# A change to a kernel

A Trainium2 kernel in raw Bass. Each change is traced through the code before it is run; then its result is given, and at the end why.

## The inputs

From the reference program:

~~~python
kernel_name = 'mk_conv_attn_hybrid_d2_conv_nhwc512_r4_b99737'
~~~

The reference program's inputs, by name, type and shape:

~~~text
x: float32 [8, 16, 16, 128]
L0_conv_Wf: float32 [128, 16]
L0_conv_bf: float32 [16]
L0_conv_Wg: float32 [128, 16]
L0_conv_bg: float32 [16]
L0_conv_Wh: float32 [128, 16]
L0_conv_bh: float32 [16]
L0_conv_Wv: float32 [16, 128]
L0_conv_bv: float32 [128]
L0_conv_gamma: float32 []
L1_attn_theta_attn: float32 [16]
L1_attn_phi_ffn: float32 [8]
L1_attn_W_comb: float32 [128, 128]
L1_attn_b_comb: float32 [128]
L1_attn_W1: float32 [512, 8]
L1_attn_b1: float32 [512]
L1_attn_W2: float32 [128, 512]
L1_attn_b2: float32 [128]
L1_attn_ln1_g: float32 [128]
L1_attn_ln1_b: float32 [128]
L1_attn_ln2_g: float32 [128]
L1_attn_ln2_b: float32 [128]
L1_ffn_expert_sel: float32 [32, 128]
L1_ffn_keys: float32 [32, 128, 32]
L1_ffn_values: float32 [32, 32, 128]
~~~

## The kernel

This version passes the check below. Parts that the changes do not touch are left out, as marked.

~~~python
from contextlib import ExitStack
import math
import concourse.bass as bass
from concourse import mybir
# ... lines 5 to 10 stand in the diff
P = 128
ROUND = 1.5 * 2.0 ** 23
TWO_PI_HI = 6.28125
# ... lines 14 to 36 stand in the diff
    N = IH * IW
    TB = N // P
    D = Wf.shape[1]
    DK = theta.shape[0]
    H = C // DK
    FF, NQ = W1.shape
    FB = FF // P
    E, _, HE = keys.shape
    EB = E * HE // P
    EPB = P // HE
    assert C == P and D == DK == 16 and TB == 2 and 2 * N == 512 and E * 3 == 96
    xv = x.rearrange("b h w c -> b (h w) c").rearrange("b (t p) c -> b p t c", p=P)
    ov = out.rearrange("b h w c -> b (h w) c").rearrange("b (t p) c -> b p t c", p=P)
    with ExitStack() as es:
        def sb(name, shape, dt=F32):
            return es.enter_context(nc.sbuf_tensor(name, shape, dt))
        def ps(name, dt=F32):
            return es.enter_context(nc.psum_tensor(name, [P, 2048 // (4 if dt == F32 else 2)], dt))
        def sem(name):
            return es.enter_context(nc.semaphore(name))
        s_ident = sem("s_ident")
        s_spread_set = sem("s_spread_set")
# ... lines 59 to 63 left out
        s_whT = sem("s_whT")
        s_wv_ps = sem("s_wv_ps")
# ... lines 66 to 71 stand in the diff
        s_w2T = sem("s_w2T")
        s_selT_ps = sem("s_selT_ps")
        s_selT = sem("s_selT")
        s_phi_step = sem("s_phi_step")
        s_phi_clamp = sem("s_phi_clamp")
        s_phi_cos = sem("s_phi_cos")
        s_w1_step = sem("s_w1_step")
        s_w1_stack = sem("s_w1_stack")
        s_w1T_ps = sem("s_w1T_ps")
        s_w1T = sem("s_w1T")
        s_theta2 = sem("s_theta2")
# ... lines 83 to 99 left out
        s_xr = sem("s_xr")
# ... lines 101 to 112 left out
        s_y_r2 = sem("s_y_r2")
        s_y_clamp = sem("s_y_clamp")
        s_y_cos = sem("s_y_cos")
        s_y_bias = sem("s_y_bias")
        s_scan = sem("s_scan")
        s_p_aug = sem("s_p_aug")
        s_left_h = sem("s_left_h")
        s_left_l = sem("s_left_l")
        s_right = sem("s_right")
        s_LT_ps = sem("s_LT_ps")
# ... lines 123 to 136 left out
        s_z_stats = sem("s_z_stats")
        s_z_mv = sem("s_z_mv")
# ... lines 139 to 145 stand in the diff
        s_q_k1 = sem("s_q_k1")
        s_q_k = sem("s_q_k")
        s_q_r1 = sem("s_q_r1")
        s_q_r2 = sem("s_q_r2")
        s_q_clamp = sem("s_q_clamp")
        s_q_cos = sem("s_q_cos")
# ... lines 152 to 160 left out
        s_z2 = sem("s_z2")
        s_n_stats = sem("s_n_stats")
        s_n_mv = sem("s_n_mv")
# ... lines 164 to 170 stand in the diff
        s_u_mv = sem("s_u_mv")
        s_u_var = sem("s_u_var")
# ... lines 173 to 194 left out
        s_out_ps = sem("s_out_ps")
        s_out_sb = sem("s_out_sb")
# ... lines 197 to 202 stand in the diff
        spread = sb("spread", [3 * E, EB, P], BF16)
        scanmask = sb("scanmask", [P, TB * C])
        minushalf = sb("minushalf", [P, TB])
        wproj = sb("wproj", [P, 2 * D + C])
        wh_sb = sb("wh_sb", [P, D])
        whT_sb = sb("whT_sb", [D, P])
        wv_sb = sb("wv_sb", [D, C])
        bh_sb = sb("bh_sb", [D, 1])
        bh_row = sb("bh_row", [D, P])
        bfg = sb("bfg", [P, 2 * D])
        bv_b = sb("bv_b", [P, C])
        gam = sb("gam", [P, 1])
        rc = sb("rc", [P, C])
        theta_b = sb("theta_b", [P, DK])
        theta2 = sb("theta2", [P, DK])
        phi_b = sb("phi_b", [P, NQ])
        phi_t = sb("phi_t", [P, 6, NQ])
        wc_sb = sb("wc_sb", [P, C])
# ... lines 221 to 227 stand in the diff
        QK = 9 * NQ + 3
        w1_st = sb("w1_st", [P, FB, QK], BF16)
        w1T_sb = sb("w1T_sb", [QK, FF], BF16)
        bc_b = sb("bc_b", [P, C])
        b2_b = sb("b2_b", [P, C])
        g1_b = sb("g1_b", [P, C])
        be1_b = sb("be1_b", [P, C])
        g2_b = sb("g2_b", [P, C])
        be2_b = sb("be2_b", [P, C])
        sel_sb = sb("sel_sb", [E, C])
        selT_sb = sb("selT_sb", [P, E])
        keys_sb = sb("keys_sb", [P, E, HE])
        val_sb = sb("val_sb", [P, EB, C])
        X = sb("X", [P, NB, TB, C])
# ... lines 242 to 255 left out
        T1 = sb("T1", [P, NB, TB, C])
        st = sb("st", [P, 4, NB, TB, 6])
        mv = sb("mv", [P, 4, NB, TB, 2])
        var = sb("var", [P, 4, NB, TB])
        rstd = sb("rstd", [P, 4, NB, TB])
        Y = sb("Y", [P, 2, TB, C])
        YB = sb("YB", [P, 4, TB, C])
        ARG = sb("ARG", [P, 2, 6, TB, C])
        CS = sb("CS", [P, 2, TB, C])
        SC = sb("SC", [P, 2, TB, C])
        PA = sb("PA", [P, 2, TB, H, 32])
        LS = sb("LS", [P, 2, TB, H, 2, 2, DK], F16)
        RS = sb("RS", [P, 2, TB, H, 2, 2, DK], F16)
        LT = sb("LT", [P, H // 2, N], F16)
        RT = sb("RT", [P, 2, H // 2, N], F16)
        EB_ = sb("EB_", [P, H, TB, N])
        CT = sb("CT", [P, 2 * N])
        ard = sb("ard", [P, 2 * H])
        CX = sb("CX", [P, TB, C])
# ... lines 275 to 281 stand in the diff
        QC = sb("QC", [P, NB, TB, NQ])
        QR = sb("QR", [P, NB, TB, NQ])
        QM = sb("QM", [P, NB, TB, NQ])
        QS = sb("QS", [P, NB, TB, QK], BF16)
        QT = sb("QT", [QK, N], BF16)
# ... lines 287 to 293 stand in the diff
        SE = sb("SE", [P, NB, TB, E])
        SG = sb("SG", [P, NB, TB, E + 6])
        V8 = sb("V8", [P, NB, TB, 8])
        R8 = sb("R8", [P, NB, TB, 8])
        SR = sb("SR", [P, NB, TB, E + 6])
        W = sb("W", [P, NB, TB, E])
# ... lines 300 to 306 left out
        attn_ps = ps("attn_ps")
        sc_ps = [ps("sc0_ps"), ps("sc1_ps")]
        ffn_ps = ps("ffn_ps")
        gate_ps = ps("gate_ps")
        wide_ps = ps("wide_ps")
        moe_ps = ps("moe_ps")
        def b16(bank, dt=BF16):
# ... lines 314 to 387 stand in the diff
                    pe.wait_ge(s_t0, b)
                if b == 0:
                    pe.wait_ge(s_wproj_sb, 1)
                for t in range(TB):
                    last = tr(conv_ps[:, t * P:(t + 1) * P], X[:, b, t, :], ident[:, :])
                last.then_inc(s_xT_ps, 1)
            def conv_project(b):
# ... lines 395 to 399 left out
            def conv_stack(b):
# ... lines 401 to 407 left out
            def conv_scores(b):
# ... lines 409 to 413 left out
            def conv_turn(b):
                pe.wait_ge(s_cexp, b + 1)
                for m in range(TB):
                    for t in range(TB):
                        last = tr(conv_ps[:, m * N + t * P:m * N + (t + 1) * P], EA[:, b % 2, t, m * P:(m + 1) * P],
                                  ident[:, :])
                last.then_inc(s_ET_ps, 1)
            def conv_output(b):
                pe.wait_ge(s_ET, b + 1)
                for t in range(TB):
                    for m in range(TB):
# ... lines 425 to 430 stand in the diff
                    pe.wait_ge(s_rc, 1)
                    pe.wait_ge(s_w1T, 1)
# ... lines 433 to 440 left out
                last.then_inc(s_LT_ps, 1)
                if b >= 1:
                    pe.wait_ge(s_prob, H * b)
# ... lines 444 to 448 left out
            def attn_scores(b, h):
# ... lines 450 to 457 left out
            def attn_context(b, g):
# ... lines 459 to 466 left out
            def attn_turn(b):
# ... lines 468 to 473 left out
            def attn_back(b):
# ... lines 475 to 478 left out
            def attn_combine(b):
# ... lines 480 to 483 left out
            def ffn_transpose(b):
# ... lines 485 to 492 left out
            def ffn_hidden(b, half):
# ... lines 494 to 500 left out
            def ffn_output(b):
# ... lines 502 to 507 left out
            def moe_transpose(b):
# ... lines 509 to 516 left out
            def moe_select(b):
# ... lines 518 to 522 left out
            def moe_spread(b):
# ... lines 524 to 528 left out
            def moe_out(b, q):
                pe.wait_ge(s_hw, 4 * b + q + 1)
                for t in range(TB):
                    for i in range(2):
                        k = 2 * q + i
                        last = mm(moe_ps[:, t * C:(t + 1) * C], HWT[:, q % 2, i, t * P:(t + 1) * P], val_sb[:, k, :],
                                  start=(k == 0 and t == 0), stop=(k == EB - 1), skip_group_check=True)
# ... lines 536 to 541 stand in the diff
                    k = 2 * q + i
                    last = mm(gate_ps[:, i * N:(i + 1) * N], keys_sb[:, k * EPB:(k + 1) * EPB, :].rearrange("p e h -> p (e h)"),
# ... lines 544 to 554 left out
            def moe_output(b):
                moe_out(b, 3)
            run_steps({
                "conv_transpose": conv_transpose, "conv_project": conv_project, "conv_stack": conv_stack,
                "conv_scores": conv_scores, "conv_turn": conv_turn, "conv_output": conv_output,
                "attn_transpose": attn_transpose, "attn_scores": attn_scores, "attn_context": attn_context,
                "attn_turn": attn_turn, "attn_back": attn_back, "attn_combine": attn_combine,
                "ffn_transpose": ffn_transpose, "ffn_hidden": ffn_hidden, "ffn_output": ffn_output,
                "moe_transpose": moe_transpose, "moe_select": moe_select, "moe_spread": moe_spread,
                "moe_pair": moe_pair, "moe_output": moe_output,
            })
# ... lines 566 to 585 stand in the diff
            def conv_project(b):
                act.wait_ge(s_fg, b + 1)
                if b >= 2:
                    act.wait_ge(s_O_ps, b - 1)
                v = conv_ps[:, 0:TB * (2 * D + C)].rearrange("p (t k) -> p t k", t=TB)
                copy(HW[:, b % 2], v[:, :, 2 * D:2 * D + C]).then_inc(s_hW, 1)
            def conv_scores(b):
# ... lines 593 to 599 left out
            def proj_cos(b):
                act.wait_ge(s_y_clamp, b + 1)
# ... lines 602 to 607 stand in the diff
                if b >= 1:
                    act.wait_ge(s_ctx_ps, 2 * (b - 1) + h // 4 + 1)
                fn(EB_[:, h, :, :].rearrange("p t n -> p (t n)"), sc_ps[h % 2][:, :], ACT.Exp,
                   scale=1.0 / math.sqrt(DK)).then_inc(s_prob, 1)
            def attn_context(b, g):
                if g == 1:
                    act.wait_ge(s_ctx_ps, 2 * b + 2)
                    copy(CT[:, :], attn_ps[:, :]).then_inc(s_CT, 1)
            def attn_back(b):
                act.wait_ge(s_ctxT_ps, b + 1)
                copy(CXT[:, :], attn_ps[:, 0:N]).then_inc(s_ctxT, 1)
            def ffn_cos(b):
                act.wait_ge(s_q_clamp, b + 1)
                fn(QC[:, b], QA[:, b % 2, 5], ACT.Sin).then_inc(s_q_cos, 1)
            def ffn_hidden(b, half):
# ... lines 623 to 625 left out
                fn(HID[:, 2 * half:2 * half + 2, :].rearrange("p k n -> p (k n)"), ffn_ps[:, :], ACT.Relu).then_inc(s_hid, 1)
            def moe_transpose(b):
                act.wait_ge(s_xtT_ps, b + 1)
                copy(XTT[:, b % 2, :], moe_ps[:, 0:N]).then_inc(s_xtT, 1)
            def moe_select(b):
                act.wait_ge(s_sel_ps, b + 1)
                fn(SE[:, b].rearrange("p t e -> p (t e)"), moe_ps[:, 0:TB * E], ACT.Exp, scale=-1.0).then_inc(s_sel_e, 1)
            def moe_pair(b, q):
                n = 4 * b + q
                act.wait_ge(s_gate_ps, n + 1)
                if n >= 2:
                    act.wait_ge(s_hw, n - 1)
# ... lines 638 to 643 stand in the diff
            })
        @block.vector
        def _(dve):
            V = nc.vector
            def norm_stats(b, src, which, stats, mvs):
# ... lines 649 to 652 left out
                for t in range(TB):
                    last = V.bn_aggr(mv[:, which, b, t, :], st[:, which, b, t, :])
                last.then_inc(mvs, 1)
            def norm_apply(b, dst, src, which, rs, done):
                dve.wait_ge(rs, b + 1)
# ... lines 658 to 663 stand in the diff
            V.tensor_scalar(theta2[:, :], theta_b[:, :], math.pi / 2, None, ALU.add).then_inc(s_theta2, 1)
            V.tensor_scalar(phi_t[:, 0, :], phi_b[:, :], math.pi / 2, None, ALU.add).then_inc(s_phi_step, 1)
            dve.wait_ge(s_phi_step, 1)
            V.tensor_scalar(phi_t[:, 1, :], phi_t[:, 0, :], 0.5 / math.pi, ROUND, ALU.mult, ALU.add).then_inc(s_phi_step, 1)
            dve.wait_ge(s_phi_step, 2)
            V.tensor_scalar(phi_t[:, 2, :], phi_t[:, 1, :], ROUND, None, ALU.subtract).then_inc(s_phi_step, 1)
            dve.wait_ge(s_phi_step, 3)
            V.scalar_tensor_tensor(out=phi_t[:, 3, :], in0=phi_t[:, 2, :], scalar=-TWO_PI_HI, in1=phi_t[:, 0, :],
                                   op0=ALU.mult, op1=ALU.add).then_inc(s_phi_step, 1)
            dve.wait_ge(s_phi_step, 4)
            V.scalar_tensor_tensor(out=phi_t[:, 1, :], in0=phi_t[:, 2, :], scalar=-TWO_PI_LO, in1=phi_t[:, 3, :],
                                   op0=ALU.mult, op1=ALU.add).then_inc(s_phi_step, 1)
            dve.wait_ge(s_phi_step, 5)
            V.tensor_scalar(phi_t[:, 4, :], phi_t[:, 1, :], PI_F32, -PI_F32, ALU.min, ALU.max).then_inc(s_phi_clamp, 1)
# ... lines 678 to 699 stand in the diff
                V.tensor_tensor(FGs[:, b], v[:, :, 0:2 * D], bfg[:, None, :].to_broadcast([P, TB, 2 * D]), ALU.add).then_inc(s_fg, 1)
            def conv_stack(b):
# ... lines 702 to 704 left out
                V.tensor_copy(FGT[:, b % 2, :], b16(conv_ps)[:, 0:2 * N]).then_inc(s_stack, 1)
            def conv_scores(b):
# ... lines 707 to 709 left out
            def conv_turn(b):
# ... lines 711 to 717 left out
                V.tensor_scalar(gden[:, b, :], rden[:, b, :], gam[:, 0:1], None, ALU.mult).then_inc(s_cgain, 1)
            def conv_output(b):
                dve.wait_ge(s_O_ps, b + 1)
                dve.wait_ge(s_xr, b + 1)
                dve.wait_ge(s_cgain, b + 1)
                for t in range(TB):
# ... lines 724 to 729 stand in the diff
            def proj_angle(b):
                if b >= 2:
                    dve.wait_ge(s_y_bias, b - 1)
                norm_apply(b, Y[:, b % 2], T0[:, b], 0, s_y_rstd, s_y)
            def proj_reduce(b):
                dve.wait_ge(s_y_k, b + 1)
                if b >= 2:
                    dve.wait_ge(s_y_clamp, b - 1)
                A = ARG[:, b % 2]
                V.scalar_tensor_tensor(out=A[:, 3], in0=A[:, 2], scalar=-TWO_PI_HI, in1=A[:, 0],
                                       op0=ALU.mult, op1=ALU.add).then_inc(s_y_r1, 1)
# ... lines 741 to 746 stand in the diff
                    dve.wait_ge(s_p_aug, 2 * (b - 1))
                dve.wait_ge(s_const_set, 3)
                V.tensor_tensor_scan(SC[:, b % 2].rearrange("p t c -> p (t c)"), scanmask[:, :],
                                     CS[:, b % 2].rearrange("p t c -> p (t c)"), 1.0, ALU.max, ALU.mult).then_inc(s_scan, 1)
            def proj_split(b):
                dve.wait_ge(s_left_h, b + 1)
                V.tensor_tensor(LS[:, b % 2, :, :, 1].rearrange("p t h j d -> p (t h) j d"),
                                PA[:, b % 2, :, :, None, 0:DK].rearrange("p t h j d -> p (t h) j d").to_broadcast([P, TB * H, 2, DK]),
                                LS[:, b % 2, :, :, 0].rearrange("p t h j d -> p (t h) j d"), ALU.subtract).then_inc(s_left_l, 1)
            def attn_transpose(b):
                dve.wait_ge(s_LT_ps, b + 1)
                if b >= 1:
                    dve.wait_ge(s_score_ps, H * b)
# ... lines 760 to 762 left out
                for i in range(2):
                    q = slice(64 * i, 64 * i + 64)
                    V.tensor_copy(RT[q, i, :, :].rearrange("p j n -> p (j n)"), b16(sc_ps[0], F16)[q, :]).then_inc(s_RT, 1)
            def attn_turn(b):
                dve.wait_ge(s_CTT_ps, b + 1)
                v = attn_ps[:, :].rearrange("p (k d) -> p k d", d=32)
                V.reciprocal(ard[:, :], v[:, :, DK]).then_inc(s_arden, 1)
                dve.wait_ge(s_arden, b + 1)
                V.tensor_tensor(CX[:, :, :].rearrange("p t (h d) -> p (t h) d", d=DK), v[:, :, 0:DK],
                                ard[:, :, None].to_broadcast([P, 2 * H, DK]), ALU.mult).then_inc(s_ctx, 1)
            def attn_combine(b):
                dve.wait_ge(s_comb_ps, b + 1)
                dve.wait_ge(s_y_bias, b + 1)
                V.tensor_tensor(Z[:, b % 2], tb_of(attn_ps[:, 0:TB * C]), YB[:, b % 4], ALU.add).then_inc(s_z, 1)
            def ffn_norm(b):
# ... lines 778 to 785 stand in the diff
                V.scalar_tensor_tensor(out=A[:, 3], in0=A[:, 2], scalar=-TWO_PI_HI, in1=A[:, 0],
                                       op0=ALU.mult, op1=ALU.add).then_inc(s_q_r1, 1)
# ... lines 788 to 793 stand in the diff
                    dve.wait_ge(s_hid_ps, 2 * b)
                V.tensor_copy(QT[:, :], b16(ffn_ps)[0:QK, 0:N]).then_inc(s_qT, 1)
            def ffn_output(b):
                dve.wait_ge(s_ffn_ps, b + 1)
                dve.wait_ge(s_x1_bias, b + 1)
                V.tensor_tensor(Z2[:, b % 2], tb_of(ffn_ps[:, 0:TB * C]), X1B[:, b % 2], ALU.add).then_inc(s_z2, 1)
# ... lines 800 to 808 stand in the diff
                if b >= 2:
                    dve.wait_ge(s_xtT_ps, b - 1)
                norm_apply(b, XTK[:, b % 2], T1[:, b], 3, s_u_rstd, s_xt)
            def moe_select(b):
                dve.wait_ge(s_sel_e, b + 1)
                V.tensor_scalar(SE[:, b], SE[:, b], 1.0, None, ALU.add).then_inc(s_sel_1, 1)
                dve.wait_ge(s_sel_1, b + 1)
                V.reciprocal(SG[:, b, :, 0:E], SE[:, b]).then_inc(s_sel_s, 1)
# ... lines 817 to 820 left out
            def moe_topk(b):
# ... lines 822 to 828 left out
            def moe_spread(b):
# ... lines 830 to 833 left out
            def moe_pair(b, q):
# ... lines 835 to 840 left out
            def moe_output(b):
# ... lines 842 to 855 left out
        def _(pool):
# ... lines 857 to 866 left out
            G.memset(scanmask[:, :].rearrange("p (g d) -> p g d", d=DK)[:, :, 1:2], 1.0).then_inc(s_const_set, 1)
            G.memset(SG[:, :, :, E:E + 6], -1.0).then_inc(s_const_set, 1)
            G.memset(R8[:, :, :, 2:8], -1.0).then_inc(s_const_set, 1)
            G.memset(minushalf[:, :], -0.5).then_inc(s_ones_set, 1)
            G.memset(PA[:, :, :, :, DK:32], 1.0).then_inc(s_ones_set, 1)
            G.memset(QS[:, :, :, 9 * NQ:QK], 1.0).then_inc(s_ones_set, 1)
            G.memset(RT[:, :, :, :], 0.0).then_inc(s_zeroed, 1)
            pool.wait_ge(s_zeroed, 1)
            for i in range(3):
                if i:
                    pool.wait_ge(s_spread_set, i)
                v = spread[i * E:(i + 1) * E, :, :].rearrange("p k (e h) -> p k e h", e=EPB)
# ... lines 879 to 886 stand in the diff
                G.tensor_scalar(var[:, which, b, :], mv[:, which, b, :, 1], EPS, 1.0, ALU.add, ALU.mult).then_inc(vs, 1)
                pool.wait_ge(vs, b + 1)
                G.tensor_tensor(rstd[:, which, b, :], var[:, which, b, :], minushalf[:, :], ALU.pow).then_inc(rs, 1)
            def reduce_angle(b, A, a, k1, k):
                pool.wait_ge(a, b + 1)
                G.tensor_scalar(A[:, 1], A[:, 0], 0.5 / math.pi, ROUND, ALU.mult, ALU.add).then_inc(k1, 1)
                pool.wait_ge(k1, b + 1)
                G.tensor_scalar(A[:, 2], A[:, 1], -ROUND, 1.0, ALU.add, ALU.mult).then_inc(k, 1)
            def conv_transpose(b):
                pool.wait_ge(x_in[b], 16)
                G.tensor_tensor(XR[:, b], X[:, b], rc[:, None, :].to_broadcast([P, TB, C]), ALU.add).then_inc(s_xr, 1)
            def conv_project(b):
# ... lines 899 to 908 left out
                G.tensor_tensor(FGr[:, b].rearrange("p t (s d) -> p t s d", s=2), FGs[:, b].rearrange("p t (s d) -> p t s d", s=2),
                                FGp[:, b % 2, :, :, 0], ALU.subtract).then_inc(s_fg_r, 1)
# ... lines 911 to 914 left out
                G.tensor_tensor(st_f[:, :, 2], three(FGr[:, b], 0), st_f[:, :, 1], ALU.subtract).then_inc(s_fg_l, 1)
                G.tensor_tensor(st_g[:, :, :, 2], three(FGr[:, b], 1), st_g[:, :, :, 1], ALU.subtract).then_inc(s_fg_l, 1)
            def proj_norm(b):
# ... lines 918 to 923 stand in the diff
                                Y[:, b % 2].rearrange("p t (h d) -> p (t h) d", d=DK),
                                theta2[:, None, :].to_broadcast([P, TB * H, DK]), ALU.add).then_inc(s_y_arg, 1)
                reduce_angle(b, ARG[:, b % 2], s_y_arg, s_y_k1, s_y_k)
# ... lines 927 to 937 stand in the diff
                    pool.wait_ge(s_ctx_ps, 2 * (b - 1))
                    pool.wait_ge(s_RT_ps, b - 1)
                q = SC[:, b % 2].rearrange("p t (h d) -> p (t h) d", d=DK)
                c = CS[:, b % 2].rearrange("p t (h d) -> p (t h) d", d=DK)
# ... lines 942 to 974 stand in the diff
                    return src[:, :, None, :].to_broadcast([P, TB, 3, NQ])
                pool.wait_ge(s_q_cos, b + 1)
                G.tensor_copy(v[:, :, 0], three(QC[:, b])).then_inc(s_q_h, 1)
                pool.wait_ge(s_q_h, b + 1)
                G.tensor_tensor(QR[:, b], QC[:, b], v[:, :, 0, 0], ALU.subtract).then_inc(s_q_r, 1)
# ... lines 980 to 982 left out
                G.tensor_tensor(v[:, :, 2], three(QR[:, b]), v[:, :, 1], ALU.subtract).then_inc(s_q_l, 1)
            def norm_second(b):
                if b >= 2:
# ... lines 986 to 996 stand in the diff
                pool.wait_ge(s_rest, b + 1)
                G.tensor_tensor(W[:, b], SG[:, b, :, 0:E], SR[:, b, :, 0:E], ALU.subtract).then_inc(s_w, 1)
# ... lines 999 to 1001 left out
                G.tensor_tensor(WR[:, b], W[:, b], WP[:, b, :, 0, :], ALU.subtract).then_inc(s_w_r, 1)
                pool.wait_ge(s_w_r, b + 1)
                G.tensor_copy(WP[:, b, :, 1, :], WR[:, b]).then_inc(s_w_m, 1)
                pool.wait_ge(s_w_m, b + 1)
# ... lines 1006 to 1013 stand in the diff
        "L0_conv_bv", "L0_conv_gamma", "L1_attn_theta_attn", "L1_attn_phi_ffn", "L1_attn_W_comb", "L1_attn_b_comb",
        "L1_attn_W1", "L1_attn_b1", "L1_attn_W2", "L1_attn_b2", "L1_attn_ln1_g", "L1_attn_ln1_b", "L1_attn_ln2_g",
        "L1_attn_ln2_b", "L1_ffn_expert_sel", "L1_ffn_keys", "L1_ffn_values"]
def kernel(**inputs):
# ... lines 1018 to 1023 left out
    for name in _INS:
        a = _np.ascontiguousarray(inputs[name])
        arrays[f"in_{name}"] = a
        args.append(nc.dram_tensor(f"in_{name}", a.shape, _mybir.dt.from_np(a.dtype), kind="ExternalInput").ap())
    x = inputs["x"]
    args.append(nc.dram_tensor("out_0", x.shape, _mybir.dt.from_np(_np.dtype("float32")), kind="ExternalOutput").ap())
# ... lines 1030 to 1032 left out
~~~

## The check

Each version is built for the chip and then run in the instruction-level simulator with its race detector on. The run must end, and the outputs must be finite and agree with the reference within bounds. A version can fail by a data race, a semaphore race, a deadlock, NaN or inf, wrong values, a read of memory that it has not written, or a refusal by the build. The simulator fills memory that was never written with NaN and refuses most reads of bytes that still belong to an earlier tile.

## Change 1, to the kernel above

~~~diff
--- before.py
+++ after.py
@@ -5,6 +5,7 @@
 F32 = mybir.dt.float32
 BF16 = mybir.dt.bfloat16
 F16 = mybir.dt.float16
+U32 = mybir.dt.uint32
 ALU = mybir.AluOpType
 ACT = mybir.ActivationFunctionType
 AX = mybir.AxisListType
@@ -14,23 +15,20 @@
 TWO_PI_LO = 2.0 * math.pi - TWO_PI_HI
 PI_F32 = 3.1415925
 EPS = 1e-5
-CONV, PROJ, ATTN, FFN, NORM, MOE = 0, 1, 2, 3, 4, 5
-LAST_LAG = MOE
-ORDER = [
-    ("attn_transpose", ATTN, None), ("moe_transpose", MOE, None), ("conv_transpose", CONV, None),
-    ("proj_norm", PROJ, None), ("moe_select", MOE, None), ("attn_scores", ATTN, 0), ("attn_scores", ATTN, 1),
-    ("conv_project", CONV, None), ("ffn_norm", FFN, None), ("attn_scores", ATTN, 2),
-    ("proj_angle", PROJ, None), ("moe_topk", MOE, None), ("attn_scores", ATTN, 3),
-    ("conv_stack", CONV, None), ("attn_context", ATTN, 0), ("ffn_angle", FFN, None), ("norm_second", NORM, None),
-    ("attn_scores", ATTN, 4), ("moe_spread", MOE, None), ("conv_scores", CONV, None),
-    ("moe_pair", MOE, 0), ("proj_reduce", PROJ, None), ("attn_scores", ATTN, 5), ("attn_scores", ATTN, 6),
-    ("moe_pair", MOE, 1), ("conv_turn", CONV, None), ("attn_scores", ATTN, 7),
-    ("ffn_cos", FFN, None), ("proj_cos", PROJ, None),
-    ("moe_pair", MOE, 2), ("attn_context", ATTN, 1), ("ffn_transpose", FFN, None), ("conv_output", CONV, None),
-    ("norm_third", NORM, None), ("proj_split", PROJ, None), ("attn_turn", ATTN, None),
-    ("ffn_hidden", FFN, 0), ("moe_pair", MOE, 3), ("attn_back", ATTN, None), ("ffn_hidden", FFN, 1),
-    ("attn_combine", ATTN, None), ("moe_output", MOE, None), ("ffn_output", FFN, None),
-]
+START = {
+    "conv_transpose": 0.047, "conv_project": 0.163, "conv_stack": 0.302, "conv_scores": 0.442, "conv_turn": 0.581,
+    "conv_output": 0.744,
+    "proj_norm": 1.07, "proj_angle": 1.233, "proj_reduce": 1.488, "proj_cos": 1.651, "proj_split": 1.791,
+    "attn_transpose": 2.0, "attn_scores0": 2.116, "attn_scores1": 2.14, "attn_scores2": 2.209,
+    "attn_scores3": 2.279, "attn_context0": 2.326, "attn_scores4": 2.395, "attn_scores5": 2.512,
+    "attn_scores6": 2.535, "attn_scores7": 2.605, "attn_context1": 2.698, "attn_turn": 2.814, "attn_back": 2.884,
+    "attn_combine": 2.93,
+    "ffn_norm": 3.186, "ffn_angle": 3.349, "ffn_cos": 3.628, "ffn_transpose": 3.721, "ffn_hidden0": 3.837,
+    "ffn_hidden1": 3.907, "ffn_output": 3.977,
+    "norm_second": 4.372, "norm_third": 4.767,
+    "moe_transpose": 5.023, "moe_select": 5.093, "moe_topk": 5.256, "moe_spread": 5.419, "moe_pair0": 5.465,
+    "moe_pair1": 5.558, "moe_pair2": 5.674, "moe_pair3": 5.86, "moe_output": 5.953,
+}
 def build(nc, x, Wf, bf, Wg, bg, Wh, bh, Wv, bv, gamma, theta, phi, W_comb, b_comb, W1, b1, W2, b2,
           ln1_g, ln1_b, ln2_g, ln2_b, expert_sel, keys, values, out):
     NB, IH, IW, C = x.shape
@@ -66,6 +64,7 @@
         s_rc_ps = sem("s_rc_ps")
         s_rc = sem("s_rc")
         s_bh_row = sem("s_bh_row")
+        s_b1T_ps = sem("s_b1T_ps")
         s_wcT_ps = sem("s_wcT_ps")
         s_wcT = sem("s_wcT")
         s_w2T_ps = sem("s_w2T_ps")
@@ -139,7 +138,6 @@
         s_z_var = sem("s_z_var")
         s_z_rstd = sem("s_z_rstd")
         s_z_n = sem("s_z_n")
-        s_z_g = sem("s_z_g")
         s_x1 = sem("s_x1")
         s_x1_bias = sem("s_x1_bias")
         s_q_arg = sem("s_q_arg")
@@ -164,7 +162,6 @@
         s_n_var = sem("s_n_var")
         s_n_rstd = sem("s_n_rstd")
         s_n_n = sem("s_n_n")
-        s_n_g = sem("s_n_g")
         s_t0_bias = sem("s_t0_bias")
         s_t1 = sem("s_t1")
         s_u_stats = sem("s_u_stats")
@@ -197,6 +194,8 @@
         x_in = [sem(f"x_in{b}") for b in range(NB)]
         stored = [sem(f"stored{i}") for i in range(2)]
         w_in = sem("w_in")
+        w2_in = sem("w2_in")
+        w3_in = sem("w3_in")
         ident = sb("ident", [P, P])
         identb = sb("identb", [P, P], BF16)
         identh = sb("identh", [P, P], F16)
@@ -221,7 +220,8 @@
         wcT_sb = sb("wcT_sb", [P, C])
         w2_sb = sb("w2_sb", [P, FF])
         w2T_sb = sb("w2T_sb", [P, FB, C])
-        w1_sb = sb("w1_sb", [P, FB, NQ + 1])
+        w1_sb = sb("w1_sb", [P, FB, NQ])
+        b1_sb = sb("b1_sb", [FB, P])
         w1_c = sb("w1_c", [P, FB, NQ + 1])
         w1_r = sb("w1_r", [P, FB, NQ + 1])
         w1_p = sb("w1_p", [P, FB, 3, NQ + 1], BF16)
@@ -275,7 +275,6 @@
         CXT = sb("CXT", [P, N])
         Z = sb("Z", [P, 2, TB, C])
         ZN = sb("ZN", [P, 2, TB, C])
-        ZG = sb("ZG", [P, 2, TB, C])
         X1 = sb("X1", [P, 2, TB, C])
         X1B = sb("X1B", [P, 2, TB, C])
         QA = sb("QA", [P, 2, 6, TB, NQ])
@@ -287,7 +286,6 @@
         HID = sb("HID", [P, FB, N])
         Z2 = sb("Z2", [P, 2, TB, C])
         NN = sb("NN", [P, 2, TB, C])
-        NG = sb("NG", [P, 2, TB, C])
         T0B = sb("T0B", [P, 2, TB, C])
         XTK = sb("XTK", [P, 2, TB, C])
         XTT = sb("XTT", [P, 2, N])
@@ -314,74 +312,57 @@
             return bank[:, :].bitcast(dt)
         def tb_of(ap):
             return ap.rearrange("p (t c) -> p t c", t=TB)
-        loads = []
         block = es.enter_context(nc.Block())
         @block.sync
         def _(sp):
             sp.dma_start(X[:, 0], xv[0]).then_inc(x_in[0], 16)
-            n = 0
-            def load(dst, src):
+            for dst, src in ((wproj[:, 0:D], Wf), (wproj[:, D:2 * D], Wg), (wh_sb[:, :], Wh), (wv_sb[:, :], Wv),
+                             (bfg[:, 0:D], bf.partition_broadcast(P)), (bfg[:, D:2 * D], bg.partition_broadcast(P))):
                 sp.dma_start(dst, src).then_inc(w_in, 16)
-                loads.append(1)
-            load(wproj[:, 0:D], Wf)
-            load(wproj[:, D:2 * D], Wg)
-            load(wh_sb[:, :], Wh)
-            load(wv_sb[:, :], Wv)
-            load(bh_sb[:, :], bh.rearrange("(d o) -> d o", o=1))
-            load(bfg[:, 0:D], bf.partition_broadcast(P))
-            load(bfg[:, D:2 * D], bg.partition_broadcast(P))
-            load(bv_b[:, :], bv.partition_broadcast(P))
-            load(gam[:, :], gamma.partition_broadcast(P))
-            load(theta_b[:, :], theta.partition_broadcast(P))
-            load(phi_b[:, :], phi.partition_broadcast(P))
-            load(w1_sb[:, :, 0:NQ], W1.rearrange("(k p) q -> p k q", p=P))
-            sp.dma_start(w1_sb[:, :, NQ:NQ + 1], b1.rearrange("(k p o) -> p k o", p=P, o=1),
-                         allow_slow_non_contiguous=True).then_inc(w_in, 16)
-            load(wc_sb[:, :], W_comb)
-            load(w2_sb[:, :], W2)
-            load(sel_sb[:, :], expert_sel)
-            load(bc_b[:, :], b_comb.partition_broadcast(P))
-            load(b2_b[:, :], b2.partition_broadcast(P))
-            load(g1_b[:, :], ln1_g.partition_broadcast(P))
-            load(be1_b[:, :], ln1_b.partition_broadcast(P))
-            load(g2_b[:, :], ln2_g.partition_broadcast(P))
-            load(be2_b[:, :], ln2_b.partition_broadcast(P))
-            for b in range(1, NB):
+            for b in range(1, 3):
                 sp.dma_start(X[:, b], xv[b]).then_inc(x_in[b], 16)
-            load(keys_sb[:, :, :], keys.rearrange("e d h -> d e h"))
-            load(val_sb[:, :, :], values.rearrange("(k e) h v -> (e h) k v", k=EB))
+            for dst, src in ((wc_sb[:, :], W_comb), (w2_sb[:, :], W2), (sel_sb[:, :], expert_sel), (b2_b[:, :], b2.partition_broadcast(P))):
+                sp.dma_start(dst, src).then_inc(w2_in, 16)
+            for b in range(3, NB):
+                sp.dma_start(X[:, b], xv[b]).then_inc(x_in[b], 16)
+            sp.dma_start(val_sb[:, :, :], values.rearrange("(k e) h v -> (e h) k v", k=EB)).then_inc(w3_in, 16)
             for b in range(NB):
                 sp.wait_ge(s_out_sb, b + 1)
                 sp.dma_start(ov[b], OB[:, b % 2]).then_inc(stored[b % 2], 16)
             for i in range(2):
                 sp.wait_ge(stored[i], 16 * (NB // 2))
-        NLOADS = 24
-        W_LOADED = 16 * NLOADS
+        W_LOADED = 16 * 11
+        W2_LOADED = 16 * 11
+        W3_LOADED = 16 * 2
         def run_steps(steps):
-            for k in range(NB + LAST_LAG):
-                for name, lag, arg in ORDER:
-                    b = k - lag
-                    if name in steps and 0 <= b < NB:
-                        steps[name](b) if arg is None else steps[name](b, arg)
+            for _, b, name in sorted((b + at, b, name) for name, at in START.items() for b in range(NB)):
+                step = name.rstrip("0123456789")
+                if name in steps:
+                    steps[name](b)
+                elif step in steps:
+                    steps[step](b, int(name[len(step):]))
         @block.tensor
         def _(pe):
             mm, tr = nc.tensor.matmul, nc.tensor.transpose
             pe.wait_ge(w_in, W_LOADED)
             pe.wait_ge(s_ident, 6)
             tr(conv_ps[0:D, 0:P], wh_sb[:, :], ident[:, :]).then_inc(s_whT_ps, 1)
-            tr(attn_ps[:, 0:P], wc_sb[:, :], ident[:, :]).then_inc(s_wcT_ps, 1)
-            for k in range(FB):
-                last = tr(ffn_ps[:, k * P:(k + 1) * P], w2_sb[:, k * P:(k + 1) * P], ident[:, :])
-            last.then_inc(s_w2T_ps, 1)
-            tr(moe_ps[:, 0:E], sel_sb[:, :], ident[0:E, 0:E]).then_inc(s_selT_ps, 1)
+            pe.wait_ge(s_bh_row, 1)
+            mm(sc_ps[0][:, 0:C], bh_row[:, :], wv_sb[:, :], start=True, stop=True).then_inc(s_rc_ps, 1)
             pe.wait_ge(s_whT, 1)
             mm(conv_ps[:, 0:C], whT_sb[:, :], wv_sb[:, :], start=True, stop=True).then_inc(s_wv_ps, 1)
-            pe.wait_ge(s_bh_row, 1)
-            mm(sc_ps[0][:, 0:C], bh_row[:, :], wv_sb[:, :], start=True, stop=True).then_inc(s_rc_ps, 1)
-            pe.wait_ge(s_w1_stack, 5)
-            for k in range(FB):
-                last = tr(b16(sc_ps[1])[0:QK, k * P:(k + 1) * P], w1_st[:, k, :], identb[:, :])
-            last.then_inc(s_w1T_ps, 1)
+            def turn_weights():
+                pe.wait_ge(w2_in, W2_LOADED)
+                tr(attn_ps[:, 0:P], wc_sb[:, :], ident[:, :]).then_inc(s_wcT_ps, 1)
+                for k in range(FB):
+                    last = tr(ffn_ps[:, k * P:(k + 1) * P], w2_sb[:, k * P:(k + 1) * P], ident[:, :])
+                last.then_inc(s_w2T_ps, 1)
+                tr(moe_ps[:, 0:E], sel_sb[:, :], ident[0:E, 0:E]).then_inc(s_selT_ps, 1)
+                tr(wide_ps[:, 0:FB], b1_sb[:, :], ident[0:FB, 0:FB]).then_inc(s_b1T_ps, 1)
+                pe.wait_ge(s_w1_stack, 5)
+                for k in range(FB):
+                    last = tr(b16(sc_ps[1])[0:QK, k * P:(k + 1) * P], w1_st[:, k, :], identb[:, :])
+                last.then_inc(s_w1T_ps, 1)
             def conv_transpose(b):
                 pe.wait_ge(x_in[b], 16)
                 if b:
@@ -425,6 +406,8 @@
                         last = mm(conv_ps[:, t * C:(t + 1) * C], ETs[:, b % 2, m, t * P:(t + 1) * P],
                                   HW[:, b % 2, m, :], start=(m == 0), stop=(m == TB - 1))
                 last.then_inc(s_O_ps, 1)
+                if b == 0:
+                    turn_weights()
             def attn_transpose(b):
                 if b == 0:
                     pe.wait_ge(s_wcT, 1)
@@ -536,6 +519,10 @@
                 last.then_inc(s_out_ps, 1)
             def moe_pair(b, q):
                 n = 4 * b + q
+                if n == 0:
+                    pe.wait_ge(w3_in, W3_LOADED)
+                    pe.wait_ge(s_spread_set, 3)
+                    pe.wait_ge(s_w1_step, 5)
                 if n:
                     pe.wait_ge(s_relu, n)
                 for i in range(2):
@@ -566,20 +553,32 @@
         @block.scalar
         def _(act):
             copy, fn = nc.scalar.copy, nc.scalar.activation
+            act.dma_start(bh_sb[:, :], bh.rearrange("(d o) -> d o", o=1)).then_inc(w_in, 16)
+            for dst, src in ((bv_b, bv), (gam, gamma), (theta_b, theta), (phi_b, phi)):
+                act.dma_start(dst[:, :], src.partition_broadcast(P)).then_inc(w_in, 16)
+            act.dma_start(w1_sb[:, :, 0:NQ], W1.rearrange("(k p) q -> p k q", p=P)).then_inc(w2_in, 16)
+            act.dma_start(b1_sb[:, :], b1.rearrange("(k p) -> k p", p=P)).then_inc(w2_in, 16)
+            act.dma_start(keys_sb[:, :, :], keys.rearrange("e d h -> d e h")).then_inc(w3_in, 16)
+            for dst, src in ((g1_b, ln1_g), (be1_b, ln1_b), (g2_b, ln2_g), (be2_b, ln2_b), (bc_b, b_comb)):
+                act.dma_start(dst[:, :], src.partition_broadcast(P)).then_inc(w2_in, 16)
             act.wait_ge(s_whT_ps, 1)
             copy(whT_sb[:, :], conv_ps[0:D, 0:P]).then_inc(s_whT, 1)
-            act.wait_ge(s_wcT_ps, 1)
-            copy(wcT_sb[:, :], attn_ps[:, 0:P]).then_inc(s_wcT, 1)
-            act.wait_ge(s_w2T_ps, 1)
-            copy(w2T_sb[:, :, :].rearrange("p k c -> p (k c)"), ffn_ps[:, :]).then_inc(s_w2T, 1)
-            act.wait_ge(s_selT_ps, 1)
-            copy(selT_sb[:, :], moe_ps[:, 0:E]).then_inc(s_selT, 1)
             act.wait_ge(s_wv_ps, 1)
             copy(wproj[:, 2 * D:2 * D + C], conv_ps[:, 0:C]).then_inc(s_wproj_sb, 1)
             act.wait_ge(s_phi_clamp, 1)
             fn(phi_t[:, 5, :], phi_t[:, 4, :], ACT.Sin).then_inc(s_phi_cos, 1)
-            act.wait_ge(s_w1T_ps, 1)
-            copy(w1T_sb[:, :], b16(sc_ps[1])[0:QK, 0:FF]).then_inc(s_w1T, 1)
+            def turn_weights():
+                act.wait_ge(s_wcT_ps, 1)
+                copy(wcT_sb[:, :], attn_ps[:, 0:P]).then_inc(s_wcT, 1)
+                act.wait_ge(s_w2T_ps, 1)
+                copy(w2T_sb[:, :, :].rearrange("p k c -> p (k c)"), ffn_ps[:, :]).then_inc(s_w2T, 1)
+                act.wait_ge(s_selT_ps, 1)
+                copy(selT_sb[:, :], moe_ps[:, 0:E]).then_inc(s_selT, 1)
+                act.wait_ge(s_w1T_ps, 1)
+                copy(w1T_sb[:, :], b16(sc_ps[1])[0:QK, 0:FF]).then_inc(s_w1T, 1)
+            def conv_output(b):
+                if b == 0:
+                    turn_weights()
             def conv_transpose(b):
                 act.wait_ge(s_xT_ps, b + 1)
                 copy(XT[:, b % 2, :], conv_ps[:, 0:N]).then_inc(s_xT, 1)
@@ -602,6 +601,13 @@
                 if b >= 2:
                     act.wait_ge(s_p_aug, 2 * (b - 1))
                 fn(CS[:, b % 2], ARG[:, b % 2, 5], ACT.Sin).then_inc(s_y_cos, 1)
+            def proj_split(b):
+                act.wait_ge(s_p_aug, 2 * b + 2)
+                if b >= 2:
+                    act.wait_ge(s_LT_ps, b - 1)
+                a = PA[:, b % 2].rearrange("p t h d -> p (t h) d")
+                l = LS[:, b % 2].rearrange("p t h i j d -> p (t h) i j d")
+                copy(l[:, :, 0], a[:, :, None, 0:DK].to_broadcast([P, TB * H, 2, DK])).then_inc(s_left_h, 1)
             def attn_scores(b, h):
                 n = H * b + h
                 act.wait_ge(s_score_ps, n + 1)
@@ -638,6 +644,7 @@
                 fn(HR[:, q % 2, :], gate_ps[:, :], ACT.Relu).then_inc(s_relu, 1)
             run_steps({
                 "conv_transpose": conv_transpose, "conv_project": conv_project, "conv_scores": conv_scores,
+                "conv_output": conv_output, "proj_split": proj_split,
                 "proj_cos": proj_cos, "attn_scores": attn_scores, "attn_context": attn_context, "attn_back": attn_back,
                 "ffn_cos": ffn_cos, "ffn_hidden": ffn_hidden, "moe_transpose": moe_transpose,
                 "moe_select": moe_select, "moe_pair": moe_pair,
@@ -658,6 +665,16 @@
                 for t in range(TB):
                     last = V.tensor_scalar(dst[:, t, :], src[:, t, :], mv[:, which, b, t, 0:1], rstd[:, which, b, t:t + 1],
                                            ALU.subtract, ALU.mult)
+                last.then_inc(done, 1)
+            def norm_affine(b, dst, tmp, src, which, rs, gain, plus, half, done):
+                dve.wait_ge(rs, b + 1)
+                for t in range(TB):
+                    V.scalar_tensor_tensor(out=tmp[:, t, :], in0=src[:, t, :], scalar=mv[:, which, b, t, 0:1],
+                                           in1=gain, op0=ALU.subtract, op1=ALU.mult).then_inc(half, 1)
+                for t in range(TB):
+                    dve.wait_ge(half, 2 * b + t + 1)
+                    last = V.scalar_tensor_tensor(out=dst[:, t, :], in0=tmp[:, t, :], scalar=rstd[:, which, b, t:t + 1],
+                                                  in1=plus[t], op0=ALU.mult, op1=ALU.add)
                 last.then_inc(done, 1)
             dve.wait_ge(w_in, W_LOADED)
             V.tensor_copy(bh_row[:, :], bh_sb[:, 0:1].to_broadcast([D, P])).then_inc(s_bh_row, 1)
@@ -678,22 +695,26 @@
             dve.wait_ge(s_rc_ps, 1)
             V.scalar_tensor_tensor(out=rc[:, :], in0=sc_ps[0][:, 0:C], scalar=gam[:, 0:1], in1=bv_b[:, :],
                                    op0=ALU.mult, op1=ALU.add).then_inc(s_rc, 1)
-            dve.wait_ge(s_phi_cos, 1)
-            V.tensor_copy(w1_c[:, :, NQ:NQ + 1], w1_sb[:, :, NQ:NQ + 1])
-            V.tensor_tensor(w1_c[:, :, 0:NQ], w1_sb[:, :, 0:NQ], phi_t[:, 5:6, :].to_broadcast([P, FB, NQ]), ALU.mult).then_inc(s_w1_step, 1)
-            dve.wait_ge(s_w1_step, 1)
-            V.tensor_copy(w1_p[:, :, 0, :], w1_c[:, :, :]).then_inc(s_w1_step, 1)
-            dve.wait_ge(s_w1_step, 2)
-            V.tensor_tensor(w1_r[:, :, :], w1_c[:, :, :], w1_p[:, :, 0, :], ALU.subtract).then_inc(s_w1_step, 1)
-            dve.wait_ge(s_w1_step, 3)
-            V.tensor_copy(w1_p[:, :, 1, :], w1_r[:, :, :]).then_inc(s_w1_step, 1)
-            dve.wait_ge(s_w1_step, 4)
-            V.tensor_tensor(w1_p[:, :, 2, :], w1_r[:, :, :], w1_p[:, :, 1, :], ALU.subtract).then_inc(s_w1_step, 1)
-            dve.wait_ge(s_w1_step, 5)
-            for k in range(FB):
-                V.tensor_copy(w1_st[:, k, 0:9 * NQ].rearrange("p (i j q) -> p i j q", i=3, j=3),
-                              w1_p[:, k, None, :, 0:NQ].to_broadcast([P, 3, 3, NQ])).then_inc(s_w1_stack, 1)
-            V.tensor_copy(w1_st[:, :, 9 * NQ:QK], w1_p[:, :, :, NQ]).then_inc(s_w1_stack, 1)
+            def stack_w1():
+                dve.wait_ge(w2_in, W2_LOADED)
+                dve.wait_ge(s_phi_cos, 1)
+                dve.wait_ge(s_b1T_ps, 1)
+                V.tensor_copy(w1_c[:, :, NQ], wide_ps[:, 0:FB])
+                V.tensor_tensor(w1_c[:, :, 0:NQ], w1_sb[:, :, :], phi_t[:, 5:6, :].to_broadcast([P, FB, NQ]),
+                                ALU.mult).then_inc(s_w1_step, 1)
+                dve.wait_ge(s_w1_step, 1)
+                V.tensor_copy(w1_p[:, :, 0, :], w1_c[:, :, :]).then_inc(s_w1_step, 1)
+                dve.wait_ge(s_w1_step, 2)
+                V.tensor_tensor(w1_r[:, :, :], w1_c[:, :, :], w1_p[:, :, 0, :], ALU.subtract).then_inc(s_w1_step, 1)
+                dve.wait_ge(s_w1_step, 3)
+                V.tensor_copy(w1_p[:, :, 1, :], w1_r[:, :, :]).then_inc(s_w1_step, 1)
+                dve.wait_ge(s_w1_step, 4)
+                V.tensor_tensor(w1_p[:, :, 2, :], w1_r[:, :, :], w1_p[:, :, 1, :], ALU.subtract).then_inc(s_w1_step, 1)
+                dve.wait_ge(s_w1_step, 5)
+                for k in range(FB):
+                    V.tensor_copy(w1_st[:, k, 0:9 * NQ].rearrange("p (i j q) -> p i j q", i=3, j=3),
+                                  w1_p[:, k, None, :, 0:NQ].to_broadcast([P, 3, 3, NQ])).then_inc(s_w1_stack, 1)
+                V.tensor_copy(w1_st[:, :, 9 * NQ:QK], w1_p[:, :, :, NQ]).then_inc(s_w1_stack, 1)
             def conv_project(b):
                 dve.wait_ge(s_proj_ps, b + 1)
                 v = conv_ps[:, 0:TB * (2 * D + C)].rearrange("p (t k) -> p t k", t=TB)
@@ -724,6 +745,8 @@
                     last = V.scalar_tensor_tensor(out=T0[:, b, t, :], in0=conv_ps[:, t * C:(t + 1) * C],
                                                   scalar=gden[:, b, t:t + 1], in1=XR[:, b, t, :], op0=ALU.mult, op1=ALU.add)
                 last.then_inc(s_t0, 1)
+                if b == 0:
+                    stack_w1()
             def proj_norm(b):
                 dve.wait_ge(s_t0, b + 1)
                 norm_stats(b, T0[:, b], 0, s_y_stats, s_y_mv)
@@ -741,6 +764,10 @@
                 dve.wait_ge(s_y_r1, b + 1)
                 V.scalar_tensor_tensor(out=A[:, 4], in0=A[:, 2], scalar=-TWO_PI_LO, in1=A[:, 3],
                                        op0=ALU.mult, op1=ALU.add).then_inc(s_y_r2, 1)
+                dve.wait_ge(s_y_r2, b + 1)
+                if b >= 2:
+                    dve.wait_ge(s_y_cos, b - 1)
+                V.tensor_scalar(A[:, 5], A[:, 4], PI_F32, -PI_F32, ALU.min, ALU.max).then_inc(s_y_clamp, 1)
             def proj_cos(b):
                 dve.wait_ge(s_y_cos, b + 1)
                 if b >= 2:
@@ -778,8 +805,10 @@
                 dve.wait_ge(s_z, b + 1)
                 norm_stats(b, Z[:, b % 2], 1, s_z_stats, s_z_mv)
                 if b >= 2:
-                    dve.wait_ge(s_z_g, b - 1)
-                norm_apply(b, ZN[:, b % 2], Z[:, b % 2], 1, s_z_rstd, s_z_n)
+                    dve.wait_ge(s_x1_bias, b - 1)
+                    dve.wait_ge(s_q_arg, b - 1)
+                norm_affine(b, X1[:, b % 2], ZN[:, b % 2], Z[:, b % 2], 1, s_z_rstd, g1_b[:, :],
+                            [be1_b[:, :]] * TB, s_z_n, s_x1)
             def ffn_angle(b):
                 dve.wait_ge(s_q_k, b + 1)
                 A = QA[:, b % 2]
@@ -788,6 +817,10 @@
                 dve.wait_ge(s_q_r1, b + 1)
                 V.scalar_tensor_tensor(out=A[:, 4], in0=A[:, 2], scalar=-TWO_PI_LO, in1=A[:, 3],
                                        op0=ALU.mult, op1=ALU.add).then_inc(s_q_r2, 1)
+                dve.wait_ge(s_q_r2, b + 1)
+                if b >= 2:
+                    dve.wait_ge(s_q_cos, b - 1)
+                V.tensor_scalar(A[:, 5], A[:, 4], PI_F32, -PI_F32, ALU.min, ALU.max).then_inc(s_q_clamp, 1)
             def ffn_transpose(b):
                 dve.wait_ge(s_qT_ps, b + 1)
                 if b >= 1:
@@ -800,9 +833,9 @@
             def norm_second(b):
                 dve.wait_ge(s_z2, b + 1)
                 norm_stats(b, Z2[:, b % 2], 2, s_n_stats, s_n_mv)
-                if b >= 2:
-                    dve.wait_ge(s_n_g, b - 1)
-                norm_apply(b, NN[:, b % 2], Z2[:, b % 2], 2, s_n_rstd, s_n_n)
+                dve.wait_ge(s_t0_bias, b + 1)
+                norm_affine(b, T1[:, b], NN[:, b % 2], Z2[:, b % 2], 2, s_n_rstd, g2_b[:, :],
+                            [T0B[:, b % 2, t, :] for t in range(TB)], s_n_n, s_t1)
             def norm_third(b):
                 dve.wait_ge(s_t1, b + 1)
                 norm_stats(b, T1[:, b], 3, s_u_stats, s_u_mv)
@@ -879,8 +912,6 @@
                 G.affine_select(out=v, in_=v, compare_op=ALU.not_equal, fill=1.0, base=0,
                                 pattern=[[-EPB, EB], [-1, EPB], [0, HE]], channel_multiplier=1).then_inc(s_spread_set, 1)
             pool.wait_ge(s_ones_set, 3)
-            pool.wait_ge(s_spread_set, 3)
-            pool.wait_ge(w_in, W_LOADED)
             pool.wait_ge(s_rc, 1)
             def rsqrt(b, which, mvs, vs, rs):
                 pool.wait_ge(mvs, b + 1)
@@ -918,6 +949,9 @@
                 rsqrt(b, 0, s_y_mv, s_y_var, s_y_rstd)
             def proj_angle(b):
                 pool.wait_ge(s_y, b + 1)
+                if b == 0:
+                    pool.wait_ge(s_theta2, 1)
+                    pool.wait_ge(w2_in, W2_LOADED)
                 if b >= 2:
                     pool.wait_ge(s_y_r2, b - 1)
                 G.tensor_tensor(ARG[:, b % 2, 0].rearrange("p t (h d) -> p (t h) d", d=DK),
@@ -927,11 +961,6 @@
                 if b >= 4:
                     pool.wait_ge(s_z, b - 3)
                 G.tensor_tensor(YB[:, b % 4], Y[:, b % 2], bc_b[:, None, :].to_broadcast([P, TB, C]), ALU.add).then_inc(s_y_bias, 1)
-            def proj_reduce(b):
-                pool.wait_ge(s_y_r2, b + 1)
-                if b >= 2:
-                    pool.wait_ge(s_y_cos, b - 1)
-                G.tensor_scalar(ARG[:, b % 2, 5], ARG[:, b % 2, 4], PI_F32, -PI_F32, ALU.min, ALU.max).then_inc(s_y_clamp, 1)
             def proj_split(b):
                 pool.wait_ge(s_scan, b + 1)
                 if b >= 2:
@@ -942,33 +971,22 @@
                 a = PA[:, b % 2].rearrange("p t h d -> p (t h) d")
                 G.tensor_tensor(a[:, :, 1:DK], q[:, :, 1:DK], c[:, :, 0:1].to_broadcast([P, TB * H, DK - 1]), ALU.mult).then_inc(s_p_aug, 1)
                 G.tensor_copy(a[:, :, 0:1], q[:, :, DK - 1:DK]).then_inc(s_p_aug, 1)
-                pool.wait_ge(s_p_aug, 2 * b + 2)
-                l = LS[:, b % 2].rearrange("p t h i j d -> p (t h) i j d")
-                r = RS[:, b % 2].rearrange("p t h i j d -> p (t h) i j d")
-                G.tensor_copy(l[:, :, 0], a[:, :, None, 0:DK].to_broadcast([P, TB * H, 2, DK])).then_inc(s_left_h, 1)
+                l = LS[:, b % 2].rearrange("p t h i j d -> p (t h) (i j d)").bitcast(U32).rearrange("p k (i j d) -> p k i j d", i=2, j=2)
+                r = RS[:, b % 2].rearrange("p t h i j d -> p (t h) (i j d)").bitcast(U32).rearrange("p k (i j d) -> p k i j d", i=2, j=2)
                 pool.wait_ge(s_left_h, b + 1)
                 G.tensor_copy(r[:, :, :, 0], l[:, :, 0]).then_inc(s_right, 1)
                 pool.wait_ge(s_left_l, b + 1)
                 G.tensor_copy(r[:, :, :, 1], l[:, :, 1]).then_inc(s_right, 1)
             def ffn_norm(b):
                 rsqrt(b, 1, s_z_mv, s_z_var, s_z_rstd)
-                pool.wait_ge(s_z_n, b + 1)
-                G.tensor_tensor(ZG[:, b % 2], ZN[:, b % 2], g1_b[:, None, :].to_broadcast([P, TB, C]), ALU.mult).then_inc(s_z_g, 1)
-                pool.wait_ge(s_z_g, b + 1)
-                G.tensor_tensor(X1[:, b % 2], ZG[:, b % 2], be1_b[:, None, :].to_broadcast([P, TB, C]), ALU.add).then_inc(s_x1, 1)
                 pool.wait_ge(s_x1, b + 1)
-                if b >= 2:
-                    pool.wait_ge(s_z2, b - 1)
-                G.tensor_tensor(X1B[:, b % 2], X1[:, b % 2], b2_b[:, None, :].to_broadcast([P, TB, C]), ALU.add).then_inc(s_x1_bias, 1)
                 if b >= 2:
                     pool.wait_ge(s_q_r2, b - 1)
                 G.tensor_scalar(QA[:, b % 2, 0], X1[:, b % 2, :, 0:NQ], math.pi / 2, 1.0, ALU.add, ALU.mult).then_inc(s_q_arg, 1)
                 reduce_angle(b, QA[:, b % 2], s_q_arg, s_q_k1, s_q_k)
-            def ffn_angle(b):
-                pool.wait_ge(s_q_r2, b + 1)
-                if b >= 2:
-                    pool.wait_ge(s_q_cos, b - 1)
-                G.tensor_scalar(QA[:, b % 2, 5], QA[:, b % 2, 4], PI_F32, -PI_F32, ALU.min, ALU.max).then_inc(s_q_clamp, 1)
+                if b >= 2:
+                    pool.wait_ge(s_z2, b - 1)
+                G.tensor_tensor(X1B[:, b % 2], X1[:, b % 2], b2_b[:, None, :].to_broadcast([P, TB, C]), ALU.add).then_inc(s_x1_bias, 1)
             def ffn_cos(b):
                 v = QS[:, b, :, 0:9 * NQ].rearrange("p t (i j q) -> p t i j q", i=3, j=3)
                 def three(src):
@@ -986,11 +1004,6 @@
                     pool.wait_ge(s_t1, b - 1)
                 G.tensor_tensor(T0B[:, b % 2], T0[:, b], be2_b[:, None, :].to_broadcast([P, TB, C]), ALU.add).then_inc(s_t0_bias, 1)
                 rsqrt(b, 2, s_n_mv, s_n_var, s_n_rstd)
-                pool.wait_ge(s_n_n, b + 1)
-                G.tensor_tensor(NG[:, b % 2], NN[:, b % 2], g2_b[:, None, :].to_broadcast([P, TB, C]), ALU.mult).then_inc(s_n_g, 1)
-                pool.wait_ge(s_n_g, b + 1)
-                pool.wait_ge(s_t0_bias, b + 1)
-                G.tensor_tensor(T1[:, b], NG[:, b % 2], T0B[:, b % 2], ALU.add).then_inc(s_t1, 1)
             def norm_third(b):
                 rsqrt(b, 3, s_u_mv, s_u_var, s_u_rstd)
             def moe_topk(b):
@@ -1006,8 +1019,8 @@
                 G.tensor_tensor(WP[:, b, :, 2, :], WR[:, b], WP[:, b, :, 1, :], ALU.subtract).then_inc(s_w_l, 1)
             run_steps({
                 "conv_transpose": conv_transpose, "conv_project": conv_project, "proj_norm": proj_norm,
-                "proj_angle": proj_angle, "proj_reduce": proj_reduce, "proj_split": proj_split,
-                "ffn_norm": ffn_norm, "ffn_angle": ffn_angle, "ffn_cos": ffn_cos,
+                "proj_angle": proj_angle, "proj_split": proj_split,
+                "ffn_norm": ffn_norm, "ffn_cos": ffn_cos,
                 "norm_second": norm_second, "norm_third": norm_third, "moe_topk": moe_topk,
             })
 _INS = ["x", "L0_conv_Wf", "L0_conv_bf", "L0_conv_Wg", "L0_conv_bg", "L0_conv_Wh", "L0_conv_bh", "L0_conv_Wv",
~~~

### Trace

**Step 1. The hunks, in order.**
- `U32` is added.
- `ORDER` becomes `START`, a time per step; `run_steps` sorts by `b + at`.
- Semaphores: `s_b1T_ps`, `w2_in`, `w3_in` added; `s_z_g`, `s_n_g` removed.
- `w1_sb` shrinks to `[P, FB, NQ]`; `b1_sb` `[FB, P]` is new; `ZG`, `NG` removed.
- Sync queue: loads split over `w_in`, `w2_in`, `w3_in`; constants 176, 176, 32.
- PE prologue: the `rc` matmul moves up; weight transposes go into `turn_weights`, called after `conv_output(0)`; new transpose into `wide_ps[:, 0:FB]`.
- PE `moe_pair`: three waits at `n == 0`.
- ACT: issues twelve loads; new `turn_weights`, `conv_output`, `proj_split` (writes `LS[..., 0]`).
- DVE: `norm_affine`; `stack_w1` after `conv_output(0)`, reading `wide_ps`; both clamps move here; `ffn_norm`, `norm_second` use `norm_affine`.
- Pool: prologue waits on `s_spread_set` and `w_in` removed; `proj_angle` gains waits; clamps and affine steps removed; `RS` copies as `U32`; `X1B` moved last.

**Step 2. Load counts.** `w_in`: six on sync, `bh_sb` plus four on ACT, 11 × 16 = 176. `w2_in`: four on sync, `w1_sb`, `b1_sb` and five broadcasts on ACT, 11 × 16 = 176. `w3_in`: `val_sb`, `keys_sb`, 32. Every wait asks for the full count, so partial completions cannot meet it. The 24 old loads are all present.

**Step 3. Schedule.** The fractions of `START` keep the old order within a round (0.0, 0.023, 0.047, 0.07, 0.093, 0.116, 0.14, ...). Name parsing: "attn_scores0" gives step `attn_scores`, argument 0; "norm_second" has no digits. All four engines sort the same list.

**Step 4. Can `turn_weights` deadlock?** At time 0.744, b = 0. PE: waits `w2_in` 176, transposes, increments `s_b1T_ps`, waits `s_w1_stack` 5. DVE: finishes `T0`, then waits `w2_in`, `s_phi_cos` (ACT prologue), `s_b1T_ps`, and increments `s_w1_stack` FB + 1 = 5 times (FF = 512 fills `ffn_ps`, so FB = 4). ACT's waits are all on PE increments. No cycle. Banks: `attn_ps`, `ffn_ps`, `moe_ps`, `sc_ps[1]` are first reused at time 2.0 or later, after `attn_transpose(0)` waits `s_wcT`, `s_rc`, `s_w1T`; further lines there are left out. ACT copies `w1T_sb` last of the four.

**Step 5. `wide_ps`.** PE writes 4 columns, DVE reads after `s_b1T_ps` 1. The copy into `w1_c[:, :, NQ]` has no increment of its own; the passing code had the same form, the next instruction carries `s_w1_step`, and that queue is strict FIFO per the Trainium skill, PSUM page. PE's wait on `s_w1_stack` 5 puts every later PE write of the bank after that read. `b1_sb[k, p] = b1[k*128 + p]`, transposed gives `[p, k]`, the old layout.

**Step 6. `spread`.** Pool writes it in three `affine_select` steps, `s_spread_set` reaching 3. The old line `pool.wait_ge(s_spread_set, 3)` in the Pool prologue is removed. The new wait stands in PE `moe_pair` at `n == 0`, time 5.465. Which PE step reads `spread`? `moe_pair`'s printed matmul reads `keys_sb` into `gate_ps`; lines 544 to 554 and the body of `moe_spread` (time 5.419) are left out. If `moe_spread` reads `spread`, it does so before the new wait. Its only order then runs through later Pool increments. The second select is covered by `pool.wait_ge(s_spread_set, 2)`; the third has no Pool wait. The Trainium skill, GPSIMD Engine Reference, says each core takes its share of instructions in order and an instruction completes when all eight cores are done, so a later Pool increment that PE consumes follows the third select. The companion wait on `s_w1_step` 5 suggests `moe_pair` writes `wide_ps`. Not decided by printed lines.

**Step 7. Pool without `w_in`.** `pool.wait_ge(s_rc, 1)` stays; DVE writes `rc` after `dve.wait_ge(w_in, W_LOADED)`. `bc_b`, `b2_b`, `be2_b` are read after `pool.wait_ge(w2_in, W2_LOADED)` in `proj_angle(0)`, time 1.233. `theta2` is covered by `s_theta2` 1. DVE reads `g1_b`, `be1_b`, `g2_b` after `stack_w1`'s wait.

**Step 8. `LS` on ACT.** `proj_split(b)` waits `s_p_aug` 2b + 2 (b = 0: 2), the count after both Pool writes of `PA`. Slot b % 2 was last read for b − 2 by PE (`s_LT_ps` b − 1, waited), by DVE's subtract and by Pool's `RS` copies. Pool's copies of b − 2: Pool waits `s_left_l` b − 1 before its second copy, and increments `s_p_aug` for b later, which orders the DVE read. The Pool copies themselves precede those increments on the same queue; the `s_RT_ps` b − 1 wait in Pool `proj_split(b)` follows PE's use of `RS`, whose wait on `s_right` is left out. `PA` overwrite at b + 2: Pool saw `s_left_h` and `s_left_l` b + 1. The operand is 4-dim with a broadcast, fp32 to F16, legal for SBUF.

**Step 9. `U32` copies.** `(i j d)` = 64 F16 = 32 words, d = 8; `r[:, :, :, 0]` and `l[:, :, 0]` are both `[P, 16, 2, 8]`, as the old mapping at half width. Whether a Pool copy of uint32 passes through fp32 the Trainium skill does not say; it notes the ordinary elementwise path computes in fp32, and recommends the reinterpreting trick for DVE. Open, small risk of wrong values.

**Step 10. Clamps on DVE.** `proj_reduce(b)` waits `s_y_r2` b + 1 and `s_y_cos` b − 1, as Pool did; `ffn_angle` likewise. Overwrite of `A[:, 4]` at b + 2: `proj_reduce` waits `s_y_clamp` b − 1. `ffn_angle` has no such printed wait, but it waits `s_q_k` b + 1.

**Step 11. `norm_affine`.** ((z − mean)·g)·rstd + plus equals the old result. `half` counts 2 per b: waits 1, 2 at b = 0; 7, 8 at b = 3. Increments come from one engine in order. `X1` slot reuse waits `s_x1_bias`, `s_q_arg` b − 1, both Pool readers. `T0B`: read after `s_t0_bias` b + 1; overwritten after `s_t1` b − 1. Reuse of `Z` and `Z2` slots: `attn_combine(b)` overwrites `Z[:, b % 2]` read by `ffn_norm(b − 2)` on DVE, whose `half` waits confirm those reads. `ZN` rewrite at b + 2 follows reads that `s_x1_bias` b − 1 covers; `NN` through `s_t0_bias` b + 1, which follows `s_t1` b − 1.

**Step 12. Cycles in the moved Pool work.** `ffn_norm(b)` at b + 3.186: DVE needs `s_z_rstd` from Pool's `rsqrt`, Pool then needs `s_x1`; `s_z2` b − 1 comes at b + 1.977. `proj_split(b)`: Pool → ACT → DVE → Pool, all at one time slot; `s_LT_ps` b − 1 comes at b. No cycle appears.

**Step 13. Weighing.** No printed line shows a certain fault. The open items rank: a race report on `spread` if `moe_spread` reads it, then the `U32` copy, then a build refusal of the ACT copy. The riskiest new access shown is PE's reuse of `wide_ps`, closed by `pe.wait_ge(s_w1_stack, 5)`. The forecast is a pass, with moderate confidence.

Verdict before the run: it passes the check (chance of passing: 62 in 100).

### Result

The version failed with a data race.

~~~text
RaceCondition: Serialization hazard (Pool instruction with Q7 core 0 reading SBUF partitions 64-79 then Pool instruction with Q7 core 4 reading SBUF partitions 64-79): the earlier instruction is Pool instruction #23 and engine Pool is only synchronized with Pool instructions through #22 when the current instruction issues; two Q7 cores both reading, or both writing, the same 16 SBUF partitions at the same time can corrupt data and hang the Pool engine (seen on trn2 hardware). Make the Pool engine wait for the earlier instruction's completion before it issues the current one.
Earlier instruction:
I-3355 :  PL TensorScalarAffineSelect out=[dt.bfloat16@spread_set+65536:[[1024, 32], [1, 1024]]] in=[R[Pool_val_1065353216_3356], dt.bfloat16@spread_set+65536:[[1024, 32], [1, 1024]]] base=0 pattern=[[-4, 8], [-1, 4], [0, 32]] channel_multiplier=1 compare_op=AluOpType.not_equal fill_value=nan  update:S[s_spread_set]++1
Current instruction:
I-3361 :  PL TensorTensor wait:S[x_in0]>=16 out=[dt.float32@XR_set:[[2048, 128], [1, 256]]] in=[dt.float32@X_set:[[2048, 128], [1, 256]], dt.float32@rc_set:[[128, 128], [0, 2], [1, 128]]] op=AluOpType.add  update:S[s_xr]++1
~~~

## Trying a fix

The message names two neighbouring Pool instructions: the earlier, #23, is the third affine_select (I-3355, `i = 2`) on 32 partitions from 2E = 64; the current one is the `XR` add (I-3361) on 128 partitions. Cores count from the operand's start partition, so core 0 holds 64-79 in the select and core 4 holds them in the add. The loop's `pool.wait_ge(s_spread_set, i)` reaches only 2, hence "through #22". Deleting `pool.wait_ge(s_spread_set, 3)` from the Pool prologue set this off; the wait in PE `moe_pair` does not hold Pool, and step 6 weighed only PE's read. Pool itself needs count 3 before any step. The prologue covers every step once, and the removed `w_in` wait can stay out. No later printed Pool step starts off partition 0.

~~~diff
--- before.py
+++ after.py
@@ -913,4 +913,5 @@
                                 pattern=[[-EPB, EB], [-1, EPB], [0, HE]], channel_multiplier=1).then_inc(s_spread_set, 1)
             pool.wait_ge(s_ones_set, 3)
+            pool.wait_ge(s_spread_set, 3)
             pool.wait_ge(s_rc, 1)
             def rsqrt(b, which, mvs, vs, rs):
~~~

Count 3 is reached only when all three selects have completed, so the `XR` add and every later Pool step start after #23. The wait depends on Pool's own earlier instructions, so it adds no cycle and no space. The remaining risk is a fault that the early report hid: the `U32` copies, the broadcast copy of `LS` on the scalar engine, or a count in `norm_affine`. Steps 10 to 12 hold up, so a pass is likelier than not. Chance of passing: 82 in 100.

The patched version passed the check.

The run confirms that Pool's wait for count 3 closes the reported overlap, and no second fault showed; it was not run on a chip. The patch cures the fault at its source. It gives up one deleted line of the change, and with it the overlap of the third select with Pool's first step. The hunks of the change, such as the `U32` copies, were not tested alone.

## Why change 1 failed

The rule comes from the message: two Q7 cores must not both read, or both write, the same 16 partitions at once, even where the two instructions share no tensor. A Pool instruction's cores are counted from its operand's start partition, so a slice that starts at 64 and a full tile assign those partitions to different cores. Before the change, the prologue's wait for count 3 held Pool until the last select had completed. The message reports corruption and hangs on trn2.

The trace in hindsight. Step 6 found the deciding fact, "the third has no Pool wait", but asked only who reads `spread`. It argued that "a later Pool increment that PE consumes follows the third select", assuming the deleted wait served only the PE reader. No step looked at the next Pool instruction. The page that step cites warns that consecutive Pool instructions are no barrier between cores.

Step 13 is false where it says "No printed line shows a certain fault": the deleted wait, the select on the slice that starts at 64 and the `XR` add on 128 partitions are all printed. It ranked a race on `spread` first, but for the wrong pair; the restored wait also orders the third select before any later Pool step, so the runs do not settle whether that read was ordered without it. The `U32` copies and the ACT copy into `LS` remain in the patched version, which passed; that settles nothing about the chip.

Step 1 miscounts: ACT issues 13 loads (1 + 4 + 1 + 1 + 1 + 5), not twelve. Step 2's totals hold.

To carry over. When a Pool wait on Pool's own semaphore is removed or moved to another engine, check the Pool instructions that follow, not only the readers of the buffer. If the start partitions of the operands put different cores on the same 16 partitions, both reading or both writing, the later instruction must wait for the earlier one's completion, even with no shared tensor. Here a slice that starts at 64 is followed by a 128-partition instruction.
